# A change to a kernel

A Trainium2 kernel in raw Bass. Each change is traced through the code before it is run; then its result is given, and at the end why.

## The inputs

The reference program's inputs, by name, type and shape:

~~~text
L0_attn_x: float32 [2, 2048, 256]
L0_attn_W_aiv: float32 [256, 3072]
L0_attn_decay_bias: float32 [1024]
L0_attn_W_mix: float32 [1024, 256]
L0_attn_b_mix: float32 [256]
L0_ffn_router_DE: float32 [256, 8]
L0_ffn_w_in_shared_FD: float32 [512, 256]
L0_ffn_w_out_shared_DF: float32 [256, 512]
L0_ffn_w_swiglu_FD: float32 [512, 256]
L0_ffn_w_in_eDF: float32 [8, 256, 512]
L0_ffn_w_swiglu_eDF: float32 [8, 256, 512]
L0_ffn_w_out_eFD: float32 [8, 512, 256]
L0_c: float32 [2, 256]
L0_wmod: float32 [256, 1536]
L1_attn_Wq: float32 [256, 256]
L1_attn_Wk: float32 [64, 256]
L1_attn_Wv: float32 [64, 256]
L1_attn_Wo: float32 [256, 256]
L1_ffn_wqkv: float32 [2, 256, 1536]
L1_ffn_q_scale: float32 [2, 64]
L1_ffn_k_scale: float32 [2, 64]
L1_ffn_wo: float32 [2, 512, 256]
L1_ffn_ln_g: float32 [2, 256]
L1_ffn_ln_b: float32 [2, 256]
L1_ffn_w1: float32 [2, 256, 1364]
L1_ffn_b1: float32 [2, 1364]
L1_ffn_w2: float32 [2, 682, 256]
L1_ffn_b2: float32 [2, 256]
L1_c: float32 [2, 256]
L1_wmod: float32 [256, 1536]
~~~

## The kernel

This version passes the check below. Parts that the changes do not touch are left out, as marked.

~~~python
from contextlib import ExitStack
import numpy as np
import concourse.bass as bass
from concourse import mybir
F32 = mybir.dt.float32
BF16 = mybir.dt.bfloat16
U32 = mybir.dt.uint32
ALU = mybir.AluOpType
ACT = mybir.ActivationFunctionType
AX_X = mybir.AxisListType.X
P = 128
D = 256
# ... lines 13 to 15 left out
TPB = SEQ // P
NT = NB * TPB
# ... lines 18 to 43 left out
KI = INNER // P
# ... lines 45 to 50 left out
EXP = 8
FF = 512
KF = FF // P
def on_all(vector, n):
    return vector.rearrange("(a n) -> a n", a=1).broadcast_to([P, n])
class Pool:
# ... lines 57 to 59 left out
    def sb(self, name, shape, dt=F32):
        return self.ctx.enter_context(self.nc.sbuf_tensor(f"sb_{self.name}_{name}", shape, dt))
    def ps(self, name, shape, dt=F32):
        return self.ctx.enter_context(self.nc.psum_tensor(f"ps_{self.name}_{name}", shape, dt))
# ... lines 64 to 74 left out
        self.nc, self.keep, self.halves, self.scale, self.shift = m.nc, keep, halves, scale, shift
# ... lines 76 to 136 left out
def load_and_modulate(nc, a, keep):
    with ExitStack() as ctx:
# ... lines 139 to 148 left out
        s_c, s_w, s_x, s_k, s_bm = (m.sem(n) for n in ("c_in", "wmod_in", "x_in", "const_in", "bmix_in"))
# ... lines 150 to 152 left out
        with nc.Block() as block:
            @block.sync
            def _(sp):
                for l, name in enumerate(("L0_c", "L1_c")):
                    sp.dma_start(cT[:, l], a[name].rearrange("(k p) b -> p k b", p=P)).then_inc(s_c, 16)
# ... lines 158 to 165 left out
            def _(act):
                act.wait_ge(s_c, 32)
                nc.scalar.activation(cs[:], cT[:], ACT.Silu).then_inc(s_silu, 1)
                for n in range(12):
                    act.wait_ge(s_row, n + 1)
                    l, b, c = n // 6, n // 3 % 2, n % 3
                    nc.scalar.copy(rows[:, l, b, c * 512:(c + 1) * 512], ps_row[:, n % 2]).then_inc(s_rowcp, 1)
# ... lines 173 to 192 left out
            def _(dve):
                dve.wait_ge(s_silu, 1)
                for l in range(2):
                    for k in range(KD):
                        i = nc.vector.tensor_copy(cwide[:, l, k], cs[:, l, k].unsqueeze(2).broadcast_to([P, NB, P]))
# ... lines 198 to 233 left out
def gated_recurrence(nc, a, keep):
    x, modf, ident = keep["x"], keep["modf"], keep["ident"]
    with ExitStack() as ctx:
# ... lines 237 to 242 left out
        norm = BlockNorm(m, keep, lambda b, t, it: [x[:, bass.ds(it * TB + b * TPB + t, 1)]],
# ... lines 244 to 277 left out
        with nc.Block() as block:
# ... lines 279 to 286 left out
            def _(pool):
                with pool.Fori(0, NBLK) as it:
                    for s in range(US + 1):
                        if s >= 1:
                            b, g, par, n = (s - 1) // NG, (s - 1) % NG, (s - 1) % 2, it * US + s
                            pool.wait_ge(s_inc, n)
                            nc.gpsimd.tensor_tensor(ws[:, par].rearrange("p (c t) -> p c t", c=CPB),
                                                    ws[:, par].rearrange("p (c t) -> p c t", c=CPB),
                                                    inc[:, par].unsqueeze(2).broadcast_to([P, CPB, CHUNK]),
# ... lines 296 to 299 left out
                        if s and s % NG == 0:
                            b = s // NG - 1
                            pool.wait_ge(s_og, it * NB + b + 1)
                            nc.gpsimd.tensor_tensor(og[:], og[:], keep["bmix_gated"][:, b:b + 1].broadcast_to([P, TB, D]),
                                                    ALU.add).then_inc(s_ogb, 1)
                            pool.wait_ge(s_ogb, it * NB + b + 1)
                            xt = x[:, bass.ds(it * TB + b * TPB, TB)]
# ... lines 307 to 344 left out
            def _(dve):
# ... lines 346 to 351 left out
                with dve.Fori(0, NBLK) as it:
# ... lines 353 to 407 left out
                    for s in range(US + 1):
# ... lines 409 to 414 left out
                        if s and s % NG == 0:
# ... lines 416 to 419 left out
                            nc.vector.tensor_tensor(og[:], pso[:], keep["gates"][:, 0, 0, b:b + 1].broadcast_to([P, TB, D]),
# ... lines 421 to 456 left out
def experts(nc, a, keep):
    x, modf, ident = keep["x"], keep["modf"], keep["ident"]
    with ExitStack() as ctx:
        m = Pool(nc, ctx, "moe")
        norm = BlockNorm(m, keep, lambda b, t, it: [x[:, bass.ds(it * TB + b * TPB + t, 1)]],
# ... lines 462 to 490 left out
        with nc.Block() as block:
# ... lines 492 to 503 left out
            def _(pool):
                with pool.Fori(0, NBLK) as it:
                    for b in range(NB):
                        pool.wait_ge(s_og, it * NB + b + 1)
                        xt = x[:, bass.ds(it * TB + b * TPB, TB)]
# ... lines 509 to 528 left out
            def _(dve):
                with dve.Fori(0, NBLK) as it:
# ... lines 531 to 570 left out
                    def route(s):
# ... lines 572 to 578 left out
                        nc.vector.tensor_tensor(routed[:, e % 2], hT[:, b],
                                                psg[:, e % 2:e % 2 + 1].broadcast_to([P, KD, BLK]),
                                                ALU.mult).then_inc(s_routed, 1)
                    route(0)
                    for s in range(UE):
# ... lines 584 to 592 left out
                        if s % (EXP + 1) == EXP:
# ... lines 594 to 597 left out
                            nc.vector.tensor_tensor(og[:], pso[:], keep["gates"][:, 0, 1, b:b + 1].broadcast_to([P, TB, D]),
# ... lines 599 to 601 left out
            def _(pe):
                pe.wait_ge(s_w, 16 * (2 + 3 * EXP + 3))
                with pe.Fori(0, NBLK) as it:
# ... lines 605 to 617 left out
                    def spread(s):
# ... lines 619 to 626 left out
                        nc.tensor.matmul(psg[:, e % 2], ident[0:EXP, e:e + 1].broadcast_to([EXP, P]), gateT[:, b], start=True, stop=True).then_inc(s_gbc, 1)
                    def up(s, f):
# ... lines 629 to 634 left out
                        for j, wt in enumerate((w_in, w_sw)):
                            for k in range(KD):
                                src = routed[:, e % 2, k] if e < EXP else hT[:, b, k]
                                i = nc.tensor.matmul(ps[:, f % 2, j], wt[:, e, k, f * P:(f + 1) * P], src,
# ... lines 639 to 665 left out
def windowed_attention(nc, a, keep):
    x, modf, ident = keep["x"], keep["modf"], keep["ident"]
    with ExitStack() as outer:
        mo = Pool(nc, outer, "att")
        qT = mo.sb("qT", [P, KD, NT * P])
        kT = mo.sb("kT", [P, KD, (NT + 2) * P])
        v = mo.sb("v", [P, NT + 2, AKV * AHD])
        with ExitStack() as ctx:
            m = Pool(nc, ctx, "qkv")
            norm = BlockNorm(m, keep, lambda b, t, it: [x[:, bass.ds(it * TB + b * TPB + t, 1)]],
# ... lines 676 to 685 left out
            with nc.Block() as block:
                @block.sync
                def _(sp):
                    for dst, name in ((wq, "att_wq"), (wk, "att_wk"), (wv, "att_wv")):
                        sp.dma_start(dst[:], a[name].rearrange("(k p) n -> p k n", p=P)).then_inc(s_w, 16)
                @block.gpsimd
                def _(pool):
                    for t in (0, NT + 1):
                        nc.gpsimd.memset(kT[:, :, t * P:(t + 1) * P], 0.0).then_inc(s_pad, 1)
# ... lines 695 to 697 left out
                def _(act):
                    with act.Fori(0, NBLK) as it:
# ... lines 700 to 702 left out
                        for b in range(NB):
                            act.wait_ge(s_q, it * NB + b + 1)
                            nc.scalar.copy(qT[:, :, bass.ds(it * BLK + b * SEQ, BLK)], ps[:, 0:KD]).then_inc(s_qc, 1)
                @block.vector
                def _(dve):
                    with dve.Fori(0, NBLK) as it:
                        norm.normalise(dve, it)
                        for b in range(NB):
                            dve.wait_ge(s_k, it * NB + b + 1)
                            nc.vector.tensor_copy(kT[:, :, bass.ds(it * BLK + b * SEQ + P, BLK)],
                                                  ps[:, KD:2 * KD]).then_inc(s_kc, 1)
                            dve.wait_ge(s_v, it * NB + b + 1)
                            nc.vector.tensor_copy(v[:, bass.ds(it * TB + b * TPB + 1, TB)],
# ... lines 716 to 765 left out
        with nc.Block() as block:
# ... lines 767 to 771 left out
            def _(pool):
# ... lines 773 to 775 left out
                with pool.Fori(0, TPB) as it:
                    for b in range(NB):
                        for c in range(KD):
                            q = qT[:, c:c + 1, bass.ds(it * P + b * SEQ, P)]
                            i = nc.gpsimd.tensor_tensor(qm[:, b, c * HPC:(c + 1) * HPC], q.broadcast_to([P, HPC, P]),
                                                        headmask[:].unsqueeze(2).broadcast_to([P, HPC, P]), ALU.mult)
# ... lines 782 to 784 left out
            def _(act):
                nc.scalar.preload_act_table_set(LN_SET)
                with act.Fori(0, TPB) as it:
# ... lines 788 to 795 left out
                    for b in range(NB):
                        act.wait_ge(s_oTp, it * NB + b + 1)
                        nc.scalar.copy(oT[:, b], pso[:, b, 0:D]).then_inc(s_oT, 1)
            @block.vector
            def _(dve):
                dve.sem_inc(s_og, HEAD)
                with dve.Fori(0, TPB) as it:
# ... lines 803 to 814 left out
                    def normalise(b):
# ... lines 816 to 819 left out
                        nc.vector.tensor_tensor(o[:, b].rearrange("p (h d) -> p h d", h=AH),
                                                pso[:, b, 0:D].rearrange("p (h d) -> p h d", h=AH),
                                                ri[:, b].unsqueeze(2).broadcast_to([P, AH, AHD]), ALU.mult).then_inc(s_o, 1)
# ... lines 823 to 835 left out
                    for b in range(NB):
                        dve.wait_ge(s_og, it * NB + b + 1 + HEAD)
                        xt = x[:, bass.ds(it + b * TPB, 1)]
                        nc.vector.tensor_tensor(xt, xt, og[:, b:b + 1], ALU.add).then_inc(s_x, 1)
            @block.tensor
            def _(pe):
                pe.wait_ge(s_w, 32)
                pe.wait_ge(s_m, 32)
                with pe.Fori(0, TPB) as it:
                    def scores(r):
# ... lines 846 to 850 left out
                        for h in range(HPR):
                            hh = r % RU * HPR + h
                            c = hh // HPC
                            nc.tensor.matmul(psw[:, w, h, 0:AW], identb[:], mask[:, bass.ds(it, 1)], start=True, stop=False)
                            i = nc.tensor.matmul(psw[:, w, h, 0:AW], qm[:, b, hh], kT[:, c, bass.ds(it * P + b * SEQ, AW)],
# ... lines 856 to 865 left out
                    def values(r):
# ... lines 867 to 870 left out
                        for h in range(HPR):
                            hh = r % RU * HPR + h
                            kv = hh // AG
                            for kb in range(3):
                                i = nc.tensor.matmul(pso[:, b, hh * AHD:(hh + 1) * AHD], pT[:, w, h, kb * P:(kb + 1) * P],
                                                     v[:, bass.ds(it + b * TPB + kb, 1), kv * AHD:(kv + 1) * AHD],
# ... lines 877 to 901 left out
def enter_local_stack(nc, a, keep, y, xs_a, spill):
    x = keep["x"]
    with ExitStack() as ctx:
        m = Pool(nc, ctx, "ent")
        norm = BlockNorm(m, keep, lambda b, t, it: [x[:, bass.ds(it * TB + b * TPB + t, 1)]], None, None)
        s_m, s_y, s_zero, s_xs, s_sp = m.sem("mult"), m.sem("y"), m.sem("zero"), m.sem("shifted"), m.sem("spilled")
        with nc.Block() as block:
            @block.sync
            def _(sp):
                sp.dma_start(spill.rearrange("(t p) d -> p t d", p=P), x[:]).then_inc(s_sp, 16)
                sp.wait_ge(s_zero, 1)
                with sp.Fori(0, NBLK) as it:
                    for b in range(NB):
                        sp.wait_ge(s_y, it * NB + b + 1)
                        shift_tokens(sp, y, xs_a, b, it * TB, TB, s_xs)
# ... lines 917 to 923 left out
            def _(dve):
                nc.vector.memset(xs_a[0:1, :, 0], 0.0).then_inc(s_zero, 1)
                with dve.Fori(0, NBLK) as it:
                    norm.normalise(dve, it)
                    dve.wait_ge(s_y, it * NB + NB)
            @block.gpsimd
            def _(pool):
                pool.wait_ge(s_sp, 16)
                with pool.Fori(0, NBLK) as it:
                    for b in range(NB):
                        pool.wait_ge(norm.s_xn, it * NB + b + 1)
                        xn = norm.xn[:, b]
                        nc.gpsimd.tensor_tensor(xn, xn, keep["scale_row"][:, b:b + 1].broadcast_to([P, TB, D]),
                                                ALU.mult).then_inc(s_m, 1)
                        pool.wait_ge(s_m, it * NB + b + 1)
                        nc.gpsimd.tensor_tensor(y[:, bass.ds(it * TB + b * TPB, TB)], xn,
                                                keep["shift_row"][:, b:b + 1].broadcast_to([P, TB, D]),
                                                ALU.add).then_inc(s_y, 1)
def shift_tokens(eng, y, xs, b, tile, n, sem):
    src = y[:, bass.ds(tile + b * TPB, n), P:D]
    eng.dma_start(xs[1:P, b, bass.ds(tile, n)], src[0:P - 1]).then_inc(sem, 16)
    eng.dma_start(xs[0:1, b, bass.ds(tile + 1, n)], src[P - 1:P]).then_inc(sem, 16)
def local_attention(nc, a, keep, y, xs_a, xs_b, tabs, layer):
    ident = keep["ident"]
    cos, sin, mask, identb = tabs
    with ExitStack() as ctx:
        m = Pool(nc, ctx, "loc")
        w = m.sb("w", [P, KD, 3 * INNER])
        wo = m.sb("wo", [P, KI, D])
        scl = m.sb("scl", [P, 2, LHD])
        tc = m.sb("tc", [P, TPB, 2, LHD])
        ts = m.sb("ts", [P, TPB, 2, LHD])
        xst = m.sb("xst", [P, NB, D])
        hT = m.sb("hT", [P, NB, D])
        sq = m.sb("sq", [P, 2 * INNER])
        ss = m.sb("ss", [P, NB, 2 * LH])
        rn = m.sb("rn", [P, NB, 2 * LH])
        t1 = m.sb("t1", [P, NB, 2 * INNER])
        t2 = m.sb("t2", [P, NB, 2 * INNER])
        v = m.sb("v", [P, NB, 2, INNER])
        qT = m.sb("qT", [P, NB, KI, P])
        kT = m.sb("kT", [P, NB, KI, 2 * P])
        top = m.sb("top", [P, 2, 4])
        nb = m.sb("nb", [P, 2, 4])
        sc8 = m.sb("sc8", [P, NB, LH])
        rs = m.sb("rs", [P, NB, LH])
        ri = m.sb("ri", [P, NB, LH])
        pr = m.sb("pr", [P, 2, 4, 2 * P])
        pT = m.sb("pT", [P, 2, 8, P])
        o = m.sb("o", [P, NB, INNER])
        oT = m.sb("oT", [P, NB, INNER])
        psa = m.ps("psa", [P, 3, 512])
        psw = m.ps("psw", [P, 2, 2, 512])
        pso = m.ps("pso", [P, 512])
        names = ("w_in tab stage hTp hT qk vproj sq vcp ss ssm lnss rn sc8 t1 t2 rope ksc vprev kprev qkTp qT kT scores top "
                 "nb exp tp pTa pTb pv ri o oTp oT out y shifted")
        (s_w, s_tab, s_stage, s_hTp, s_hT, s_qk, s_v, s_sq, s_vcp, s_ss, s_ssm, s_lnss, s_rn, s_sc8, s_t1, s_t2,
         s_rope, s_ksc, s_vprev, s_kprev, s_qkTp, s_qT, s_kT, s_s, s_top, s_nb, s_e, s_tp, s_pTa, s_pTb, s_pv, s_ri,
         s_o, s_oTp, s_oT, s_out, s_y, s_xs) = (m.sem(n) for n in names.split())
        L = layer
        def tile_of(j, b, ahead):
            jj, bb = j + (b + ahead) // NB, (b + ahead) % NB
            return jj, bb, L * (TPB * NB) + jj * NB + bb
        def pipeline(eng, step):
            with eng.Fori(0, TPB - 1) as j:
                for b in range(NB):
                    step(j, b, True, True)
            step(TPB - 1, 0, True, False)
            step(TPB - 1, 1, False, False)
        def heads(t):
            return t.rearrange("p (j h d) -> p j h d", j=2, h=LH)
        with nc.Block() as block:
            @block.sync
            def _(sp):
                sp.dma_start(w[:], a["wqkv"][bass.ds(L, 1)].rearrange("a (k p) n -> p (a k) n", p=P)).then_inc(s_w, 16)
                sp.dma_start(wo[:], a["loc_wo"][bass.ds(L, 1)].rearrange("a (k p) n -> p (a k) n", p=P)).then_inc(s_w, 16)
                sp.dma_start(scl[:], a["qk_scale"][bass.ds(L, 1)].broadcast_to([P, 2, LHD])).then_inc(s_w, 16)
                with sp.Fori(0, TPB) as j:
                    for b in range(NB):
                        u = L * (TPB * NB) + j * NB + b
                        sp.wait_ge(s_y, u + 2 + L)
# ... lines 1005 to 1013 stand in the diff
                    pool.wait_ge(s_rope, u + 1)
                    pool.wait_ge(s_rn, u + 1)
                    kk = t1[:, b, INNER:].rearrange("p (h d) -> p h d", h=LH)
# ... lines 1017 to 1023 stand in the diff
                nc.gpsimd.tensor_tensor(tc[:], cos[:], scl[:].unsqueeze(1).broadcast_to([P, TPB, 2, LHD]),
                                        ALU.mult).then_inc(s_tab, 1)
                for half in range(2):
                    d, s = slice(half * 32, half * 32 + 32), slice(32 - half * 32, 64 - half * 32)
                    nc.gpsimd.tensor_tensor(ts[:, :, :, d], sin[:, :, :, d],
                                            scl[:, :, s].unsqueeze(1).broadcast_to([P, TPB, 2, 32]),
                                            ALU.mult).then_inc(s_tab, 1)
                rotate(0, L * (TPB * NB))
                def step(j, b, ahead1, ahead2):
                    _, _, u = tile_of(j, b, 0)
# ... lines 1034 to 1048 stand in the diff
            def _(act):
                def copy_input(b, u):
                    act.wait_ge(s_hTp, u + 1)
                    nc.scalar.copy(hT[:, b], psa[:, 2, 0:D]).then_inc(s_hT, 1)
                def squares(b, u):
                    act.wait_ge(s_qk, u + 1)
                    nc.scalar.activation(sq[:], psa[:, 0:2].rearrange("p a n -> p (a n)"), ACT.Square).then_inc(s_sq, 1)
                def copy_values(b, u):
                    act.wait_ge(s_v, u + 1)
                    act.wait_ge(s_vprev, u + 1)
                    nc.scalar.copy(v[:, b, 1], psa[:, 2]).then_inc(s_vcp, 1)
                def inverse_norms(b, u):
                    act.wait_ge(s_ssm, u + 1)
                    nc.scalar.activation(rn[:, b], ss[:, b], ACT.Ln, scale=SS_SCALE).then_inc(s_lnss, 1)
                    act.wait_ge(s_lnss, u + 1)
                    nc.scalar.activation(rn[:, b], rn[:, b], ACT.Exp, scale=-0.5,
                                         bias=keep["ss_log"][:, 0:1]).then_inc(s_rn, 1)
                def copy_queries(b, u):
                    act.wait_ge(s_qkTp, u + 1)
                    nc.scalar.copy(qT[:, b].rearrange("p k n -> p (k n)"), psa[:, 0]).then_inc(s_qT, 1)
                def exps(b, u, hf):
                    act.wait_ge(s_nb, 2 * u + hf + 1)
                    for h in range(4):
                        hh = hf * 4 + h % 2 * 2 + h // 2
                        i = nc.scalar.activation(pr[:, hf, h], psw[:, hf, h // 2, h % 2 * 256:h % 2 * 256 + 256], ACT.Exp,
                                                 scale=sc8[:, b, hh:hh + 1], bias=nb[:, hf, h:h + 1],
                                                 accum_out=rs[:, b, hh:hh + 1])
                    i.then_inc(s_e, 1)
                def move(b, u, hf):
                    act.wait_ge(s_tp, 2 * u + hf + 1)
                    nc.scalar.copy(pT[:, hf, 4:8].rearrange("p k n -> p (k n)"), psw[:, hf, 1]).then_inc(s_pTb, 1)
                nc.scalar.preload_act_table_set(LN_SET)
                first = L * (TPB * NB)
                copy_input(0, first)
                squares(0, first)
                copy_values(0, first)
                inverse_norms(0, first)
                copy_input(1, first + 1)
                copy_queries(0, first)
                def step(j, b, ahead1, ahead2):
                    _, _, u = tile_of(j, b, 0)
                    _, b1, u1 = tile_of(j, b, 1)
                    exps(b, u, 0)
                    exps(b, u, 1)
                    if ahead1:
                        squares(b1, u1)
                        copy_values(b1, u1)
                    move(b, u, 0)
                    move(b, u, 1)
                    if ahead1:
                        inverse_norms(b1, u1)
                    if ahead2:
                        _, b2, u2 = tile_of(j, b, 2)
                        copy_input(b2, u2)
                    act.wait_ge(s_oTp, u + 1)
                    nc.scalar.copy(oT[:, b], pso[:]).then_inc(s_oT, 1)
                    if ahead1:
                        copy_queries(b1, u1)
                pipeline(act, step)
            @block.vector
            def _(dve):
                def rotate(j, b, u):
                    dve.wait_ge(s_sq, u + 1)
                    qk = heads(psa[:, 0:2].rearrange("p a n -> p (a n)"))
                    for q in range(2):
                        cosq = tc[:, bass.ds(j, 1), q].broadcast_to([P, LH, LHD])
                        i = nc.vector.tensor_tensor(heads(t1[:, b])[:, q], qk[:, q], cosq, ALU.mult)
                    i.then_inc(s_t1, 1)
                    for q in range(2):
                        for half in range(2):
                            d, s = slice(half * 32, half * 32 + 32), slice(32 - half * 32, 64 - half * 32)
                            i = nc.vector.tensor_tensor(heads(t2[:, b])[:, q, :, d], qk[:, q, :, s],
                                                        ts[:, bass.ds(j, 1), q, d].broadcast_to([P, LH, 32]), ALU.mult)
                    i.then_inc(s_t2, 1)
                def sum_squares(b, u):
                    nc.vector.tensor_reduce(ss[:, b], sq[:].rearrange("p (h d) -> p h d", d=LHD), AX_X,
                                            ALU.add).then_inc(s_ss, 1)
                    dve.wait_ge(s_ss, u + 1)
                    nc.vector.tensor_scalar(ss[:, b], ss[:, b], 1e-24, None, ALU.max).then_inc(s_ssm, 1)
                def query_scale(b, u):
                    dve.wait_ge(s_rn, u + 1)
                    nc.vector.tensor_scalar(sc8[:, b], rn[:, b, 0:LH], QK_SCALE, None, ALU.mult).then_inc(s_sc8, 1)
                def copy_keys(b, u):
                    dve.wait_ge(s_qkTp, u + 1)
                    dve.wait_ge(s_kprev, u + 1)
                    nc.vector.tensor_copy(kT[:, b, :, P:2 * P], psa[:, 1].rearrange("p (k n) -> p k n", k=KI)
# ... lines 1135 to 1156 left out
                def step(j, b, ahead1, ahead2):
# ... lines 1158 to 1170 left out
                    nc.vector.tensor_tensor(o[:, b].rearrange("p (h d) -> p h d", h=LH),
                                            pso[:].rearrange("p (h d) -> p h d", h=LH),
                                            ri[:, b].unsqueeze(2).broadcast_to([P, LH, LHD]), ALU.mult).then_inc(s_o, 1)
# ... lines 1174 to 1177 left out
                    yt = y[:, bass.ds(j + b * TPB, 1)]
                    nc.vector.tensor_tensor(yt, pso[:, 0:D].unsqueeze(1), yt, ALU.add).then_inc(s_y, 1)
                pipeline(dve, step)
            @block.tensor
            def _(pe):
                def turn_input(b, u):
                    pe.wait_ge(s_stage, u + 1)
                    for k in range(KD):
                        i = nc.tensor.transpose(psa[:, 2, k * P:(k + 1) * P], xst[:, b, k * P:(k + 1) * P], ident[:])
# ... lines 1187 to 1202 left out
                def scores(j, b, u, hf):
# ... lines 1204 to 1206 left out
                    for i2 in range(2):
                        out = psw[:, hf, i2].rearrange("p (h w n) -> p h w n", h=2, w=2)
                        nc.tensor.matmul(out[:, :, 0], identb[:], mask[:, bass.ds(j, 1), 0:P].broadcast_to([P, 2, P]),
                                         start=True, stop=False, skip_group_check=True)
                        nc.tensor.matmul(out[:, :, 1], identb[:], mask[:, 0:1, P:2 * P].broadcast_to([P, 2, P]),
                                         start=False, stop=False, skip_group_check=True)
                    for h in range(2):
                        for i2 in range(2):
                            hh, r = hf * 4 + h * 2 + i2, i2 * LHD
                            i = nc.tensor.matmul(psw[:, hf, i2, h * 256:(h + 1) * 256], qT[r:r + LHD, b, hh // 2],
                                                 kT[r:r + LHD, b, hh // 2], start=False, stop=(h == 1),
# ... lines 1218 to 1246 left out
                def step(j, b, ahead1, ahead2):
# ... lines 1248 to 1257 left out
                    if ahead2:
                        _, b2, u2 = tile_of(j, b, 2)
                        pe.wait_ge(s_vcp, u1 + 1)
                        turn_input(b2, u2)
# ... lines 1262 to 1273 left out
def gated_mlp(nc, a, keep, y, xs_a, xs_b, layer):
    L = layer
    with ExitStack() as ctx:
        m = Pool(nc, ctx, "mlp")
        col = m.sb("col", [P, 2 * KD + 2 * KH])
        norm = BlockNorm(m, keep, lambda b, t, j: [y[:, bass.ds(j * TB + b * TPB + t, 1), 0:P],
                                                   xs_b[:, b, bass.ds(j * TB + t, 1)]],
# ... lines 1281 to 1284 left out
        b2 = m.sb("b2", [P, 1, D])
# ... lines 1286 to 1292 left out
        with nc.Block() as block:
            @block.sync
            def _(sp):
                sp.dma_start(w1[:], a["w1"][bass.ds(L, 1)].rearrange("a (k p) n -> p (a k) n", p=P)).then_inc(s_w, 16)
                full = (KH - 1) * P
                sp.dma_start(w2[:, 0:KH - 1], a["w2"][bass.ds(L, 1), 0:full].rearrange("a (k p) n -> p (a k) n", p=P)
                             ).then_inc(s_w, 16)
                sp.dma_start(w2[0:HTAIL, KH - 1:KH], a["w2"][bass.ds(L, 1), full:HID].rearrange("a p n -> p a n")
                             ).then_inc(s_w, 16)
                sp.dma_start(b2[:], a["b2"][bass.ds(L, 1)].unsqueeze(0).broadcast_to([P, 1, D])).then_inc(s_w, 16)
                sp.dma_start(col[:], a["mlp_col"][bass.ds(L, 1)].rearrange("a p n -> p (a n)")).then_inc(s_w, 16)
                with sp.Fori(0, NBLK) as j:
                    it = L * NBLK + j
                    for b in range(NB):
                        sp.wait_ge(s_y, it * NB + b + 1)
                        shift_tokens(sp, y, xs_a, b, j * TB, TB, s_xs)
            @block.gpsimd
            def _(pool):
                with pool.Fori(0, NBLK) as j:
                    it = L * NBLK + j
                    pool.wait_ge(s_w, (L + 1) * 80)
                    for b in range(NB):
                        pool.wait_ge(s_yo, it * NB + b + 1)
                        yt = y[:, bass.ds(j * TB + b * TPB, TB)]
                        nc.gpsimd.tensor_tensor(yt, yt, b2[:].broadcast_to([P, TB, D]), ALU.add).then_inc(s_y, 1)
# ... lines 1318 to 1336 left out
            def _(dve):
                with dve.Fori(0, NBLK) as j:
# ... lines 1339 to 1341 left out
                    for q in range(UF):
# ... lines 1343 to 1348 left out
                        if q == KH + 3 or q == UF - 1:
                            bb = 0 if q == KH + 3 else 1
                            dve.wait_ge(s_out, it * NB + bb + 1)
                            yt = y[:, bass.ds(j * TB + bb * TPB, TB)]
# ... lines 1353 to 1386 left out
                    down(1)
                    pe.wait_ge(s_yo, it * NB + NB)
def leave_local_stack(nc, a, keep, y, spill):
    with ExitStack() as ctx:
        m = Pool(nc, ctx, "fin")
        xr = m.sb("xr", [P, NT, D])
        s_g, s_r, s_o = m.sem("gated"), m.sem("ready"), m.sem("stored")
        s_x = [m.sem(f"x_in{n}") for n in range(NT // TB)]
        with nc.Block() as block:
            @block.vector
            def _(dve):
                for n in range(NT // TB):
                    t = slice(n * TB, (n + 1) * TB)
                    g = keep["gates"][:, 1, 1, n // NBLK:n // NBLK + 1].broadcast_to([P, TB, D])
                    nc.vector.tensor_tensor(y[:, t], y[:, t], g, ALU.mult).then_inc(s_g, 1)
            @block.gpsimd
            def _(pool):
                for n in range(NT // TB):
                    t = slice(n * TB, (n + 1) * TB)
                    pool.wait_ge(s_g, n + 1)
                    pool.wait_ge(s_x[n], 16)
                    nc.gpsimd.tensor_tensor(y[:, t], xr[:, t], y[:, t], ALU.add).then_inc(s_r, 1)
            @block.sync
            def _(sp):
                back = spill.rearrange("(t p) d -> p t d", p=P)
                out = a["y"].rearrange("(t p) d -> p t d", p=P)
                for n in range(NT // TB):
                    t = slice(n * TB, (n + 1) * TB)
                    sp.dma_start(xr[:, t], back[:, t]).then_inc(s_x[n], 16)
                for n in range(NT // TB):
                    t = slice(n * TB, (n + 1) * TB)
                    sp.wait_ge(s_r, n + 1)
                    sp.dma_start(out[:, t], y[:, t]).then_inc(s_o, 16)
                sp.wait_ge(s_o, 16 * (NT // TB))
def local_stack(nc, a, keep):
    with ExitStack() as ctx:
        m = Pool(nc, ctx, "stk")
        y = keep["x"]
        spill = nc.dram_tensor("x_aside", [NT * P, D], F32).ap()
        xs_a = m.sb("xs_a", [P, NB, TPB + 1, P])
        xs_b = m.sb("xs_b", [P, NB, TPB + 1, P])
        cos = m.sb("cos", [P, TPB, 2, LHD])
        sin = m.sb("sin", [P, TPB, 2, LHD])
        mask = m.sb("mask", [P, TPB, 2 * P], BF16)
        identb = m.sb("identb", [P, P], BF16)
        s_t, s_mk = m.sem("tables"), m.sem("masks")
        with nc.Block() as block:
            @block.sync
            def _(sp):
                for dst, name in ((cos, "cos"), (sin, "sin")):
                    sp.dma_start(dst[:], a[name]).then_inc(s_t, 16)
                sp.wait_ge(s_t, 32)
            @block.gpsimd
            def _(pool):
                for dst, name in ((mask, "loc_mask"), (identb, "ident")):
                    pool.dma_start(dst[:], a[name]).then_inc(s_mk, 16)
                pool.wait_ge(s_mk, 32)
        enter_local_stack(nc, a, keep, y, xs_a, spill)
        with nc.Fori(0, DEPTH) as layer:
            local_attention(nc, a, keep, y, xs_a, xs_b, (cos, sin, mask, identb), layer)
            gated_mlp(nc, a, keep, y, xs_a, xs_b, layer)
        leave_local_stack(nc, a, keep, y, spill)
def write_out(nc, a, keep):
    with ExitStack() as ctx:
        m = Pool(nc, ctx, "out")
        s_o = m.sem("stored")
        with nc.Block() as block:
            @block.sync
            def _(sp):
                sp.dma_start(a["y"].rearrange("(t p) d -> p t d", p=P), keep["x"][:]).then_inc(s_o, 16)
                sp.wait_ge(s_o, 16)
def build_program(nc, a, stages=(1, 2, 3, 4)):
    with ExitStack() as ctx:
        m = Pool(nc, ctx, "keep")
        keep = {
            "x": m.sb("x", [P, NT, D]),
            "ident": m.sb("ident", [P, P]),
            "modf": m.sb("modf", [P, 2, 6, KD * NB]),
            "gates": m.sb("gates", [P, 2, 2, NB, D]),
            "scale_row": m.sb("scale_row", [P, NB, D]),
            "shift_row": m.sb("shift_row", [P, NB, D]),
            "bmix_gated": m.sb("bmix_gated", [P, NB, D]),
            "eps": m.sb("eps", [P, 1]),
            "u_log": m.sb("u_log", [P, 1]),
            "ss_log": m.sb("ss_log", [P, 1]),
        }
        s_c = m.sem("consts")
        with nc.Block() as block:
            @block.vector
            def _(dve):
                nc.vector.memset(keep["eps"][:], EPS).then_inc(s_c, 1)
                nc.vector.memset(keep["u_log"][:], U_LOG).then_inc(s_c, 1)
                nc.vector.memset(keep["ss_log"][:], SS_LOG).then_inc(s_c, 1)
                dve.wait_ge(s_c, 3)
        load_and_modulate(nc, a, keep)
        if 1 in stages:
            gated_recurrence(nc, a, keep)
        if 2 in stages:
            experts(nc, a, keep)
        if 3 in stages:
            windowed_attention(nc, a, keep)
        if 4 in stages:
            local_stack(nc, a, keep)
        else:
            write_out(nc, a, keep)
def lay_out(inputs):
    c = np.ascontiguousarray
    out = {k: c(inputs[k]) for k in (
        "L0_attn_W_aiv", "L0_attn_decay_bias", "L0_attn_W_mix", "L0_attn_b_mix", "L0_wmod", "L1_wmod",
        "L0_ffn_router_DE", "L0_ffn_w_in_eDF", "L0_ffn_w_swiglu_eDF", "L0_ffn_w_out_eFD")}
    out["L0_c"], out["L1_c"] = c(np.asarray(inputs["L0_c"]).T), c(np.asarray(inputs["L1_c"]).T)
    out["x"] = c(inputs["L0_attn_x"]).reshape(NB * SEQ, D)
    out["L0_attn_decay_bias"] = c(c(inputs["L0_attn_decay_bias"]).reshape(NG, P).T)
    out["shared_in"] = c(np.asarray(inputs["L0_ffn_w_in_shared_FD"]).T)
    out["shared_sw"] = c(np.asarray(inputs["L0_ffn_w_swiglu_FD"]).T)
    out["shared_out"] = c(np.asarray(inputs["L0_ffn_w_out_shared_DF"]).T)
    out["number"] = np.arange(EXP, dtype=np.float32)
    out["ident"] = np.eye(P, dtype=np.float32)
    out["keepmask"] = (np.arange(BLK) % CHUNK != 0).astype(np.float32)
    out["att_wq"] = c(np.asarray(inputs["L1_attn_Wq"]).T)
    wk = np.asarray(inputs["L1_attn_Wk"]).T.reshape(D, AKV, 1, AHD)
    out["att_wk"] = c(np.broadcast_to(wk, (D, AKV, AG, AHD)).reshape(D, D))
    out["att_wv"] = c(np.asarray(inputs["L1_attn_Wv"]).T)
    out["att_wo"] = c(np.asarray(inputs["L1_attn_Wo"]).T)
    out.update(shape_constants())
    out["wqkv"] = c(inputs["L1_ffn_wqkv"])
    out["loc_wo"] = c(inputs["L1_ffn_wo"])
    out["qk_scale"] = np.stack([np.asarray(inputs["L1_ffn_q_scale"]), np.asarray(inputs["L1_ffn_k_scale"])], axis=1)
    out["w1"] = c(inputs["L1_ffn_w1"])
    out["w2"] = c(inputs["L1_ffn_w2"])
    out["b2"] = c(inputs["L1_ffn_b2"])
    col = np.zeros((DEPTH, 2 * KD + 2 * KH, P), np.float32)
    col[:, 0:KD] = np.asarray(inputs["L1_ffn_ln_g"]).reshape(DEPTH, KD, P)
    col[:, KD:2 * KD] = np.asarray(inputs["L1_ffn_ln_b"]).reshape(DEPTH, KD, P)
    b1 = np.asarray(inputs["L1_ffn_b1"])
    for half in range(2):
        part = np.zeros((DEPTH, KH * P), np.float32)
        part[:, :HID] = b1[:, half * HID:(half + 1) * HID]
        col[:, 2 * KD + half * KH:2 * KD + (half + 1) * KH] = part.reshape(DEPTH, KH, P)
    out["mlp_col"] = c(col.transpose(0, 2, 1))
    return out
def shape_constants():
    far = np.float32(-1e30)
    q, key = np.arange(P)[:, None], np.arange(P)[None, :]
    before = np.where(key >= q, 0, far)
    after = np.where(key <= q, 0, far)
    never = np.full((P, P), far)
    win = np.zeros((P, TPB, AW), np.float32)
    loc = np.zeros((P, TPB, 2 * P), np.float32)
    for t in range(TPB):
        win[:, t, 0:P] = loc[:, t, 0:P] = before if t else never
        win[:, t, 2 * P:] = after if t < TPB - 1 else never
        loc[:, t, P:] = after
    half = np.arange(0, LHD, 2, dtype=np.float32)
    inv_freq = np.float32(1.0) / np.float32(10000.0) ** (half / np.float32(LHD))
    t = np.arange(SEQ, dtype=np.float32)
    freqs = t[:, None] * inv_freq[None]
    base = (half + np.float32(0.4 * LHD)) / np.float32(1.4 * LHD)
    scale = (base[None].astype(np.float64) ** ((t - SEQ // 2) / 64.0)[:, None])
    cosf, sinf = np.cos(freqs.astype(np.float64)), np.sin(freqs.astype(np.float64))
    cos, sin = np.zeros((SEQ, 2, LHD)), np.zeros((SEQ, 2, LHD))
    for i, s in enumerate((scale, 1 / scale)):
        cos[:, i] = np.concatenate([cosf * s, cosf * s], axis=1)
        sin[:, i] = np.concatenate([-sinf * s, sinf * s], axis=1)
    tile = lambda x: np.ascontiguousarray(x.reshape(TPB, P, 2, LHD).transpose(1, 0, 2, 3).astype(np.float32))
    return {
        "win_mask": win, "loc_mask": loc,
        "headmask": (np.arange(P)[:, None] // AHD == np.arange(HPC)[None]).astype(np.float32),
        "cos": tile(cos), "sin": tile(sin),
    }
def kernel(**inputs):
    import concourse.bacc as bacc
    from concourse.bass_utils import run_bass_kernel_spmd
    nc = bacc.Bacc("TRN2", target_bir_lowering=False, num_devices=1)
    arrays = {f"in_{name}": value for name, value in lay_out(inputs).items()}
    aps = {name[3:]: nc.dram_tensor(name, value.shape, mybir.dt.from_np(value.dtype), kind="ExternalInput").ap()
           for name, value in arrays.items()}
# ... lines 1564 to 1567 left out
~~~

## The check

Each version is built for the chip and then run in the instruction-level simulator with its race detector on. The run must end, and the outputs must be finite and agree with the reference within bounds. A version can fail by a data race, a semaphore race, a deadlock, NaN or inf, wrong values, a read of memory that it has not written, or a refusal by the build. The simulator fills memory that was never written with NaN and refuses most reads of bytes that still belong to an earlier tile. The race detector takes semaphore waits and drains, with what follows from them, as order. Queue order serves between TensorE's matmuls and transposes, except in the row-tile case below; on another engine it does not order a compute instruction's write after an earlier compute instruction's read, whatever the distance. It also counts as data races, when nothing orders them, two engines on one PSUM bank and 32-partition quadrant, reads included; two matmuls from different row tiles of one tiling mode into one bank and quadrant; and two Pool instructions in which different Q7 cores both read or both write the same 16 partitions, the cores being counted from each operand's start partition. A wait on an engine's compute instruction covers its earlier compute instructions. Most reads of SBUF or PSUM bytes last written under another tensor's name are refused, padding included.

## Change 1, to the kernel above

~~~diff
--- before.py
+++ after.py
@@ -1005,9 +1005,11 @@
                         shift_tokens(sp, y, xs_b, b, j, 1, s_xs)
             @block.gpsimd
             def _(pool):
-                def stage(j, b, u):
-                    nc.gpsimd.tensor_copy(xst[:, b, 0:P], y[:, bass.ds(j + b * TPB, 1), 0:P])
-                    nc.gpsimd.tensor_copy(xst[:, b, P:D], xs_a[:, b, bass.ds(j, 1)]).then_inc(s_stage, 1)
+                def copy(dst, src):
+                    return nc.gpsimd.tensor_tensor(dst, src, src, ALU.max)
+                def stage(j, b):
+                    copy(xst[:, b, 0:P].unsqueeze(1), y[:, bass.ds(j + b * TPB, 1), 0:P])
+                    copy(xst[:, b, P:D].unsqueeze(1), xs_a[:, b, bass.ds(j, 1)]).then_inc(s_stage, 1)
                 def rotate(b, u):
                     pool.wait_ge(s_t2, u + 1)
                     nc.gpsimd.tensor_tensor(t1[:, b], t1[:, b], t2[:, b], ALU.add).then_inc(s_rope, 1)
@@ -1017,7 +1019,7 @@
                     nc.gpsimd.tensor_tensor(kk, kk, rn[:, b, LH:].unsqueeze(2).broadcast_to([P, LH, LHD]),
                                             ALU.mult).then_inc(s_ksc, 1)
                 for b in range(NB):
-                    stage(0, b, None)
+                    stage(0, b)
                     nc.gpsimd.memset(v[:, b, 0], 0.0).then_inc(s_vprev, 1)
                     nc.gpsimd.memset(kT[:, b, :, 0:P], 0.0).then_inc(s_kprev, 1)
                 pool.wait_ge(s_w, (L + 1) * 48)
@@ -1034,15 +1036,15 @@
                     if ahead2:
                         j2, b2, u2 = tile_of(j, b, 2)
                         pool.wait_ge(s_hTp, u2)
-                        stage(j2, b2, u2)
+                        stage(j2, b2)
                         pool.wait_ge(s_s, 2 * u + 2)
-                        nc.gpsimd.tensor_copy(kT[:, b, :, 0:P], kT[:, b, :, P:2 * P]).then_inc(s_kprev, 1)
+                        copy(kT[:, b, :, 0:P], kT[:, b, :, P:2 * P]).then_inc(s_kprev, 1)
                     if ahead1:
                         _, b1, u1 = tile_of(j, b, 1)
                         rotate(b1, u1)
                     if ahead2:
                         pool.wait_ge(s_pv, 2 * u + 2)
-                        nc.gpsimd.tensor_copy(v[:, b, 0], v[:, b, 1]).then_inc(s_vprev, 1)
+                        copy(v[:, b, 0], v[:, b, 1]).then_inc(s_vprev, 1)
                 pipeline(pool, step)
                 pool.wait_ge(s_xs, (L + 1) * (TPB * NB * 32))
             @block.scalar
~~~

### Trace

1. Hunks in order.
 - Hunk 1 adds a helper `copy(dst, src)` that issues `nc.gpsimd.tensor_tensor(dst, src, src, ALU.max)`. It drops the `u` argument of `stage`, and moves both writes into `xst` from `tensor_copy` to `copy`, with `.unsqueeze(1)` on the destinations. Touched: `xst`, `y`, `xs_a`, `s_stage`.
 - Hunk 2 turns `stage(0, b, None)` into `stage(0, b)`.
 - Hunk 3 turns `stage(j2, b2, u2)` into `stage(j2, b2)`, and moves the `kT` and `v` carry-overs to `copy`. Touched: `kT`, `v`, `s_kprev`, `s_vprev`.
 - No semaphore, wait, buffer or PSUM bank is added or removed.

2. Are the shapes in `stage` equal on all three operands? `xst` is `[P, NB, D]` with D = 256 and P = 128. `xst[:, b, 0:P]` is [128, 128], and `.unsqueeze(1)` makes it [128, 1, 128]. The source `y[:, bass.ds(j + b * TPB, 1), 0:P]` comes from `keep["x"]`, `[P, NT, D]`, and a `ds` of length 1 keeps its axis: [128, 1, 128]. The second destination, `xst[:, b, P:D].unsqueeze(1)`, is [128, 1, 128]. `xs_a` is `[P, NB, TPB + 1, P]`, so `xs_a[:, b, bass.ds(j, 1)]` is [128, 1, 128]. All agree. The method exists on such a slice: `pso[:, 0:D].unsqueeze(1)` is used in the Vector code.

3. Are the shapes in the carry-overs equal? `kT` is `[P, NB, KI, 2 * P]`; both `kT[:, b, :, 0:P]` and `kT[:, b, :, P:2 * P]` are [128, KI, 128]. `v` is `[P, NB, 2, INNER]`; `v[:, b, 0]` and `v[:, b, 1]` are [128, INNER]. The operands match without `unsqueeze`, and none needs more than two free dimensions.

4. Is the new instruction legal on this engine? Every operand is in SBUF, allocated by `m.sb` with the default `F32`. The rule of the Trainium skill's page "GPSIMD Engine Reference" that GpSimd has no PSUM access is therefore not met by any operand. The same engine already runs `tensor_tensor` with `ALU.mult` and `ALU.add` in this block, and `gated_mlp` passes a `bass.ds` view as both output and input. `ALU.max` on this engine appears in no printed line; on VectorE it stands in `ss[:, b], 1e-24, None, ALU.max`. The Trainium skill's GPSIMD page names `tensor_tensor` max only among elementwise work that VectorE does faster, which treats it as available rather than forbidden. A small doubt stays here.

5. Does max(x, x) return x? For every finite fp32 value the larger of two equal values is that value, and the page says the ordinary elementwise path computes in fp32, the buffers' own type. No bits are lost. The values are activations, rotated keys, projected values and zeros. The mask's -1e30 never passes through these buffers. A NaN would survive or vanish, but step 6 asks whether any unwritten byte is read.

6. Who writes the source bytes? For `y`, the name is `keep["x"]`, written by `enter_local_stack` on Pool, later by the Vector add into `yt` and by `gated_mlp`. For `xs_a`, slot 0 on partition 0 comes from `nc.vector.memset(xs_a[0:1, :, 0], 0.0)`, and the rest from `shift_tokens`: `xs[1:P, b, ds(tile, n)]` and `xs[0:1, b, ds(tile + 1, n)]`. `copy` reads exactly the bytes that `tensor_copy` read, once more in the second operand, so no new byte enters. The old read of `v[:, b, 1]` was preceded by the ScalarE write under `s_vcp`, which the values matmuls that raise `s_pv` rest on; the lines of those matmuls are left out.

7. First trip, layer 0. The prologue runs b = 0 and 1: `stage(0, 0)` writes `xst[:, 0]`, `s_stage` becomes 1; the memsets raise `s_vprev` and `s_kprev` to 1; for b = 1 all three become 2. The increment stays on the second `copy` of `stage`, so TensorE's `pe.wait_ge(s_stage, u + 1)` at u = 0 waits for it. The first `copy` has no increment, as before; a wait on an engine's compute instruction covers its earlier compute instructions under the check. The helper returns the instruction, so `.then_inc` has an object to act on.

8. Loop step j = 0, b = 0, u = 0. `tile_of(0, 0, 2)` gives jj = 1, bb = 0, u2 = 2. `pool.wait_ge(s_hTp, 2)` stands before `stage(1, 0)`. The transposes that read `xst[:, 0]` belong to tile 0, and count 2 means tile 1's turn has ended too, after tile 0's on TensorE. The overwrite of `xst[:, 0]` is ordered. The Pool writes of the prologue and of now to `xst[:, 0]` are ordered through `s_stage`, TensorE and `s_hTp`. Is the read of `y` slot 1 against the Vector write of `yt` at slot 0 a clash? The slots differ: `j + b * TPB` is 0 for the write and 1 for the read, and slot 1 is written by Vector only after later uses of `xst`.

9. Same step, keys. `pool.wait_ge(s_s, 2)` covers both score halves of tile 0, which read all of `kT[:, 0]`. Then `copy` reads 128:256 and writes 0:128: disjoint halves of each KI row, so no in-place overlap arises. It raises `s_kprev` to 3, and Vector's `copy_keys` for u = 2 waits `s_kprev >= 3` before rewriting 128:256. Both operands of `copy` are read by one instruction, so that instruction's completion closes both reads. The write of `kT[:, 0, :, P:2 * P]` read here came before the scores under the transposes' chain.

10. Same step, values. `pool.wait_ge(s_pv, 2)` precedes `copy(v[:, b, 0], v[:, b, 1])`, raising `s_vprev` to 3. ScalarE's `copy_values` for u = 2 waits `s_vprev >= 3` before writing `v[:, 0, 1]`. The doubled source read still ends before that increment.

11. Middle and last trips. At j = 1, b = 1, u = 3: u2 = 5, jj = 2, bb = 1, the waits are `s_hTp >= 5`, `s_s >= 8`, `s_pv >= 8`; the buffers are those of b = 1. At the tail, `step(TPB - 1, 0, True, False)` and `step(TPB - 1, 1, False, False)` have `ahead2` False, so no `copy` is issued and `rotate` runs once. Per layer each of `s_stage`, `s_kprev` and `s_vprev` rises by 2 + 2·(TPB − 1) = 2·TPB, equal to the `TPB * NB` by which u moves. Nothing is short, so no wait starves.

12. Neighbours on Pool. Could different Q7 cores meet on one set of partitions? Every operand of `copy`, `memset` and `rotate` starts at partition 0 over 128 partitions, so each core keeps its own 16 partitions, and the warning about stale reads between cores does not bite. The longer two-input time and the port shared with VectorE, per the page "SBUF — State Buffer", block only for a time; the VectorE quadrant hang concerns VectorE instructions, and these are Pool's.

13. Names. `u` in `stage` was unused in its body, so dropping it loses nothing; both call sites use the new form. `copy` inside `_` hides no name used in that block; `u2` still feeds `pool.wait_ge(s_hTp, u2)`.

14. Weighing. No ordering, shape or value fault follows from the printed lines. The riskiest new access is the doubled read of `kT[:, b, :, P:2 * P]`, closed by the `s_kprev` increment that `copy_keys` waits for; the residual doubt is `ALU.max` on Pool at build. The forecast is that the version passes.

Verdict before the run: it passes the check (chance of passing: 93 in 100).

### Result

The version was refused by the build.

~~~text
AssertionError: tensor_tensor on nc.gpsimd: max with in0 dt.float32, in1 dt.float32 and out dt.float32 has no Pool-engine datapath: with a floating-point out the Pool engine runs only pow, or add, subtract and mult on floating-point inputs (neuron-cc: NCC_IBIR766 "the Pool engine only supports pow/add/subtract/mult for float TensorTensor", or NCC_IXCG966 / NCC_IXCG083 when in0 is a 32- or 64-bit integer); use nc.vector.tensor_tensor
  line 1006, in local_attention: @block.gpsimd
  line 1022, in _: stage(0, b)
  line 1011, in stage: copy(xst[:, b, 0:P].unsqueeze(1), y[:, bass.ds(j + b * TPB, 1), 0:P])
  line 1009, in copy: return nc.gpsimd.tensor_tensor(dst, src, src, ALU.max)
~~~

## Trying a fix

The build refuses the first call of `copy`, `stage(0, b)` in the prologue: `max` with `in0`, `in1` and `out` all float32 has no Pool datapath, where a floating-point `tensor_tensor` may only use pow, add, subtract or mult. The change set it off with `return nc.gpsimd.tensor_tensor(dst, src, src, ALU.max)`; step 4 left this only as a doubt. The `kT` and `v` carry-overs go through the same line. None of the four permitted operations on `src` and `src` returns `src` for every value, so a repair that keeps this `tensor_tensor` on Pool has to supply a neutral second operand. Multiplying by a one keeps `tensor_tensor` on Pool. Placing that one in `keep`, beside `ss_log`, reuses the counted memsets before `load_and_modulate`. The `v` call gets three axes, as the broadcast operand has.

~~~diff
--- before.py
+++ after.py
@@ -1007,5 +1007,6 @@
             def _(pool):
                 def copy(dst, src):
-                    return nc.gpsimd.tensor_tensor(dst, src, src, ALU.max)
+                    one = keep["one"][:].unsqueeze(2).broadcast_to(list(src.shape))
+                    return nc.gpsimd.tensor_tensor(dst, src, one, ALU.mult)
                 def stage(j, b):
                     copy(xst[:, b, 0:P].unsqueeze(1), y[:, bass.ds(j + b * TPB, 1), 0:P])
@@ -1045,5 +1046,5 @@
                     if ahead2:
                         pool.wait_ge(s_pv, 2 * u + 2)
-                        copy(v[:, b, 0], v[:, b, 1]).then_inc(s_vprev, 1)
+                        copy(v[:, b, 0:1], v[:, b, 1:2]).then_inc(s_vprev, 1)
                 pipeline(pool, step)
                 pool.wait_ge(s_xs, (L + 1) * (TPB * NB * 32))
@@ -1472,4 +1473,5 @@
             "u_log": m.sb("u_log", [P, 1]),
             "ss_log": m.sb("ss_log", [P, 1]),
+            "one": m.sb("one", [P, 1]),
         }
         s_c = m.sem("consts")
@@ -1480,5 +1482,6 @@
                 nc.vector.memset(keep["u_log"][:], U_LOG).then_inc(s_c, 1)
                 nc.vector.memset(keep["ss_log"][:], SS_LOG).then_inc(s_c, 1)
-                dve.wait_ge(s_c, 3)
+                nc.vector.memset(keep["one"][:], 1.0).then_inc(s_c, 1)
+                dve.wait_ge(s_c, 4)
         load_and_modulate(nc, a, keep)
         if 1 in stages:
~~~

Float mult already runs on Pool in `rotate`'s neighbour `kk`, and a product with 1.0 is exact. The fourth memset raises `s_c` to 4, which the block now awaits, so `one` is written before any use, as `ss_log` is. New risks are the operand broadcast along two axes, the `shape` of a `bass.ds` slice, and four more bytes per partition before padding in an SBUF whose total is not printed. These look small; a pass is likely. Chance of passing: 86 in 100.

The patched version passed the check.

The run confirms that Pool's float32 `ALU.mult` builds with the doubly broadcast `one`, and that values and order hold in the check; the patched version was not run on a chip. The patch cures the fault for the check. It gives up `max` and the source as second operand for a product with a constant, and adds one small buffer. All the carry-overs go through the mended helper. The three-axis form of the `v` call was not tested alone. The product on `kk`, named above as a neighbour of `rotate`, stands inside `rotate` itself.

## Why change 1 failed

The rule that decides comes from the build's message: with a floating-point output, the Pool engine's `tensor_tensor` runs only pow, or add, subtract and mult on floating-point inputs. Before the change these lines were `nc.gpsimd.tensor_copy`, a different instruction that the rule does not concern.

On a chip. The build refuses this version, so no program exists and nothing reaches a chip.

The trace in hindsight. Step 4 went wrong. It took up the right question, but the table row it rests on sets "Elementwise add/mul/max on a tile" under VectorE and lists GPSIMD among the engines not to use. The step read a remark on speed as "treats it as available rather than forbidden", which the row does not state. Step 14 then kept `ALU.max` only as a residual doubt.

The kernel before the change gave a sign, though not a proof: every printed `nc.gpsimd.tensor_tensor` there whose operation can be seen uses `ALU.mult` or `ALU.add`, while the printed `ALU.max` stands on `nc.vector`.

Step 5 asked whether max(x, x) returns x, which does not matter once the operation is not available. Steps 7 to 11, on the waits and counts of the copies, hold: the patched version keeps those waits and increments and passed.

To carry over. When a change puts a new ALU operation on a Pool `tensor_tensor` with a floating-point output, check that it is pow, or that it is add, subtract or mult on floating-point inputs. A page that calls the engine slow for an operation does not show that the engine can run it.
